# Scheduling of the output-projection matmuls on the tensor engine in the last attention trip

A Trainium2 kernel in raw Bass, reviewed for correctness before it was run.

## The reference

~~~python
import numpy as np
import jax
import jax.numpy as jnp
def _softmax(x, axis=-1):
    return jax.nn.softmax(x, axis=axis)
def _gelu(x):
    return jax.nn.gelu(x, approximate=True)
def _silu(x):
    return jax.nn.silu(x)
def _sigmoid(x):
    return jax.nn.sigmoid(x)
def _layernorm(x, axis=-1, eps=1e-05):
    m = jnp.mean(x, axis=axis, keepdims=True)
    v = jnp.var(x, axis=axis, keepdims=True)
    return (x - m) / jnp.sqrt(v + eps)
def _scatter_add(tgt, idx, src, axis=0):
    return tgt.at[idx].add(src)
def _segment_sum(src, seg, n):
    return jax.ops.segment_sum(src, seg, n)
kernel_name = 'mk_adaln_d1_jaxref_r2_d6423a'
def setup_inputs(seed: int=0):
    np.random.seed(seed)
    _w = jnp.asarray
    def _L0_attn_setup():
        import jax, jax.numpy as jnp
        import numpy as np
        EMBED = 512
        EXPAND = 128
        B, T = (4, 1024)
        PI = 3.141592653589793
        EPS = 1e-05
        def _gla_scan(q, k, v, g):
            Bq, Tq, H, Dk = q.shape
            Dv = v.shape[-1]
            scale = Dk ** (-0.5)
            def step(S, inp):
                qt, kt, vt, gt = inp
                S = S * jnp.exp(gt)[..., None] + kt[..., None] * vt[..., None, :]
                o = jnp.einsum('bhk,bhkv->bhv', qt * scale, S)
                return (S, o)
            S0 = jnp.zeros((Bq, H, Dk, Dv), q.dtype)
            seq = tuple((jnp.moveaxis(a, 1, 0) for a in (q, k, v, g)))
            _, out = jax.lax.scan(step, S0, seq)
            return jnp.moveaxis(out, 0, 1)
        key = jax.random.key(seed)
        ks = jax.random.split(key, 8)
        std = 0.02
        return {'x': jax.random.normal(ks[0], (B, T, EMBED), jnp.float32), 'wq': jax.random.normal(ks[1], (EMBED, EMBED), jnp.float32) * std, 'wk': jax.random.normal(ks[2], (EMBED, EMBED), jnp.float32) * std, 'wv': jax.random.normal(ks[3], (EMBED, EMBED), jnp.float32) * std, 'wo': jax.random.normal(ks[4], (EMBED, EMBED), jnp.float32) * std, 'wg1': jax.random.normal(ks[5], (EMBED, EXPAND), jnp.float32) * std, 'wg2': jax.random.normal(ks[6], (EXPAND, EMBED), jnp.float32) * std, 'norm_w': jnp.ones((EMBED,), jnp.float32)}
    _L0_attn_in = _L0_attn_setup()
    def _L0_ffn_setup():
        import jax, jax.numpy as jnp
        import numpy as np
        DIM = 512
        def _reference_tuple_inner(x, W_r, W_k, W_v, mu_r, mu_k):
            B, T, C = x.shape
            x_prev = jnp.concatenate([jnp.zeros((B, 1, C), x.dtype), x[:, :-1, :]], axis=1)
            xr = mu_r * x + (1.0 - mu_r) * x_prev
            xk = mu_k * x + (1.0 - mu_k) * x_prev
            r = jax.nn.sigmoid(jnp.einsum('btc,dc->btd', xr, W_r))
            k = jnp.einsum('btc,dc->btd', xk, W_k)
            k_act = jnp.square(jax.nn.relu(k))
            out = r * jnp.einsum('btc,dc->btd', k_act, W_v)
            new_state = x[:, -1, :]
            return (out, new_state)
        key = jax.random.key(seed)
        ks = jax.random.split(key, 6)
        B, T, C = (8, 1024, DIM)
        x = jax.random.normal(ks[0], (B, T, C), dtype=jnp.float32)
        s = 1.0 / np.sqrt(C)
        W_r = jax.random.uniform(ks[1], (C, C), jnp.float32, -s, s)
        W_k = jax.random.uniform(ks[2], (C, C), jnp.float32, -s, s)
        W_v = jax.random.uniform(ks[3], (C, C), jnp.float32, -s, s)
        mu_r = jax.random.uniform(ks[4], (C,), jnp.float32)
        mu_k = jax.random.uniform(ks[5], (C,), jnp.float32)
        return {'x': x, 'W_r': W_r, 'W_k': W_k, 'W_v': W_v, 'mu_r': mu_r, 'mu_k': mu_k}
    _L0_ffn_in = _L0_ffn_setup()
    _L0_c = _w((lambda *s: np.random.randn(*s).astype(np.float32) * 0.05)(2, 512))
    _L0_wmod = _w((lambda *s: np.random.randn(*s).astype(np.float32) * 0.05)(512, 6 * 512) * 512 ** (-0.5))
    _d = {'L0_attn_x': _L0_attn_in['x'], 'L0_attn_wq': _L0_attn_in['wq'], 'L0_attn_wk': _L0_attn_in['wk'], 'L0_attn_wv': _L0_attn_in['wv'], 'L0_attn_wo': _L0_attn_in['wo'], 'L0_attn_wg1': _L0_attn_in['wg1'], 'L0_attn_wg2': _L0_attn_in['wg2'], 'L0_attn_norm_w': _L0_attn_in['norm_w'], 'L0_ffn_W_r': _L0_ffn_in['W_r'], 'L0_ffn_W_k': _L0_ffn_in['W_k'], 'L0_ffn_W_v': _L0_ffn_in['W_v'], 'L0_ffn_mu_r': _L0_ffn_in['mu_r'], 'L0_ffn_mu_k': _L0_ffn_in['mu_k'], 'L0_c': _L0_c, 'L0_wmod': _L0_wmod}
    _x0 = _d['L0_attn_x']
    _d['L0_attn_x'] = jax.random.normal(jax.random.fold_in(jax.random.key(seed), 1), (2, 4096, 512), dtype=_x0.dtype)
    del _x0
    return _d
def reference(L0_attn_x, L0_attn_wq, L0_attn_wk, L0_attn_wv, L0_attn_wo, L0_attn_wg1, L0_attn_wg2, L0_attn_norm_w, L0_ffn_W_r, L0_ffn_W_k, L0_ffn_W_v, L0_ffn_mu_r, L0_ffn_mu_k, L0_c, L0_wmod):
    def _L0_attn_ref(x, wq, wk, wv, wo, wg1, wg2, norm_w):
        import jax, jax.numpy as jnp
        import numpy as np
        EMBED = 512
        EXPAND = 128
        B, T = (4, 1024)
        PI = 3.141592653589793
        EPS = 1e-05
        def _gla_scan(q, k, v, g):
            Bq, Tq, H, Dk = q.shape
            Dv = v.shape[-1]
            scale = Dk ** (-0.5)
            def step(S, inp):
                qt, kt, vt, gt = inp
                S = S * jnp.exp(gt)[..., None] + kt[..., None] * vt[..., None, :]
                o = jnp.einsum('bhk,bhkv->bhv', qt * scale, S)
                return (S, o)
            S0 = jnp.zeros((Bq, H, Dk, Dv), q.dtype)
            seq = tuple((jnp.moveaxis(a, 1, 0) for a in (q, k, v, g)))
            _, out = jax.lax.scan(step, S0, seq)
            return jnp.moveaxis(out, 0, 1)
        Bx, Tx, E = x.shape
        d = EXPAND
        H = E // d
        q = jax.nn.silu(x @ wq)
        k = jax.nn.sigmoid(x @ wk)
        v = x @ wv
        f = 1.0 - k
        log_f = jnp.log(f)
        q4 = q.reshape(Bx, Tx, H, d)
        k4 = k.reshape(Bx, Tx, H, d)
        v4 = v.reshape(Bx, Tx, H, d)
        f4 = f.reshape(Bx, Tx, H, d)
        g4 = log_f.reshape(Bx, Tx, H, d)
        sign_f = jnp.sign(f4 - 0.5)
        theta = jnp.cumsum(sign_f, axis=1) * PI
        sin, cos = (jnp.sin(theta), jnp.cos(theta))
        qr = jnp.concatenate([q4 * cos, q4 * sin], axis=-1)
        kr = jnp.concatenate([k4 * cos, k4 * sin], axis=-1)
        g = jnp.concatenate([g4, g4], axis=-1)
        out = _gla_scan(qr, kr, v4, g)
        out = out.reshape(Bx, Tx, E)
        gate = jax.nn.sigmoid(x @ wg1 @ wg2)
        out = out * gate
        mu = jnp.mean(out, axis=-1, keepdims=True)
        var = jnp.mean(jnp.square(out - mu), axis=-1, keepdims=True)
        out = (out - mu) * jax.lax.rsqrt(var + EPS) * norm_w
        return out @ wo
    def _L0_ffn_ref(x, W_r, W_k, W_v, mu_r, mu_k):
        import jax, jax.numpy as jnp
        import numpy as np
        DIM = 512
        def _reference_tuple_inner(x, W_r, W_k, W_v, mu_r, mu_k):
            B, T, C = x.shape
            x_prev = jnp.concatenate([jnp.zeros((B, 1, C), x.dtype), x[:, :-1, :]], axis=1)
            xr = mu_r * x + (1.0 - mu_r) * x_prev
            xk = mu_k * x + (1.0 - mu_k) * x_prev
            r = jax.nn.sigmoid(jnp.einsum('btc,dc->btd', xr, W_r))
            k = jnp.einsum('btc,dc->btd', xk, W_k)
            k_act = jnp.square(jax.nn.relu(k))
            out = r * jnp.einsum('btc,dc->btd', k_act, W_v)
            new_state = x[:, -1, :]
            return (out, new_state)
        return _reference_tuple_inner(x, W_r, W_k, W_v, mu_r, mu_k)[0]
    x = L0_attn_x
    mod = (_silu(L0_c) @ L0_wmod).reshape(L0_c.shape[0], 6, 1, -1)
    sa, ca, ga, sb, cb, gb = (mod[:, 0], mod[:, 1], mod[:, 2], mod[:, 3], mod[:, 4], mod[:, 5])
    ga = (2 * (ga >= 0) - 1) * jnp.maximum(jnp.abs(ga), 0.25)
    gb = (2 * (gb >= 0) - 1) * jnp.maximum(jnp.abs(gb), 0.25)
    h = _layernorm(x, axis=-1) * (1 + ca) + sa
    x = x + ga * _L0_attn_ref(h, L0_attn_wq, L0_attn_wk, L0_attn_wv, L0_attn_wo, L0_attn_wg1, L0_attn_wg2, L0_attn_norm_w)
    h = _layernorm(x, axis=-1) * (1 + cb) + sb
    x = x + gb * _L0_ffn_ref(h, L0_ffn_W_r, L0_ffn_W_k, L0_ffn_W_v, L0_ffn_mu_r, L0_ffn_mu_k)
    return x
_drawn_inputs = setup_inputs
def setup_inputs(seed=0):
    import zlib
    import numpy as np
    out = dict(_drawn_inputs(seed))
    spreads = {'L0_attn_norm_w': (1.0, 0.6)}
    factors = {'L0_attn_wk': 4.746,
     'L0_attn_wg1': 8.0,
     'L0_attn_wg2': 8.0,
     'L0_ffn_W_r': 8.0,
     'L0_ffn_W_k': 3.065,
     'L0_ffn_W_v': 2.79,
     'L0_ffn_mu_r': 8.0,
     'L0_ffn_mu_k': 5.051}
    for name, (base, spread) in spreads.items():
        noise = np.random.default_rng([zlib.crc32(name.encode()), seed]).standard_normal(out[name].shape)
        drawn = base * np.exp(spread * noise) if base else spread * noise
        out[name] = jnp.asarray(drawn.astype(out[name].dtype))
    for name, factor in factors.items():
        out[name] = (out[name] * factor).astype(out[name].dtype)
    return out
~~~

## The kernel before

This version passed the check below.

Parts that the change does not touch are left out, as marked.

~~~python
import concourse.bass as bass
from concourse import mybir
from contextlib import ExitStack
F32 = mybir.dt.float32
F32R = mybir.dt.float32r
I32 = mybir.dt.int32
ALU = mybir.AluOpType
ACT = mybir.ActivationFunctionType
P = 128
B, T, E = 2, 4096, 512
H = 4
KT = E // P
TB = 256
NC = TB // P
NB = B * T // TB
BPB = NB // B
G = H * NC
LEVELS = [1, 2, 4, 8, 16, 32, 64]
NL = len(LEVELS) + 1
NM = 8
NU = len(LEVELS)
EPS = 1e-5
FLOOR = 0.25
QSCALE = float(2 * P) ** -0.5
XS = 4
def adaln_kernel(nc, x, wq, wk, wv, wo, wg1, wg2, norm_w, W_r, W_k, W_v, mu_r, mu_k, c, wmod, out):
    xf = x.rearrange("b t e -> (b t) e")
    of = out.rearrange("b t e -> (b t) e")
    x2d = nc.dram_tensor("x2_scratch", (B * T, E), F32, kind="Internal").ap()
    def sb(ctx, name, shape, dt=F32):
        return ctx.enter_context(nc.sbuf_tensor(name, shape, dt))
    def sem(ctx, name):
        return ctx.enter_context(nc.semaphore(name))
# ... lines 34 to 36 left out
    with ExitStack() as top:
        bank = [top.enter_context(nc.psum_tensor(f"bank{n}", [P, 512], F32)) for n in range(6)]
        lvl2 = top.enter_context(nc.psum_tensor("lvl2", [P, 1024], F32))
# ... lines 40 to 54 left out
        W = {}
# ... lines 56 to 100 left out
def setup(nc, sb, sem, wait, env):
# ... lines 102 to 104 left out
    GATES = (2, 5)
    COLS = (1, 0, 4, 3)
    ORDER = (1, 0, 2, 5, 4, 3)
    with ExitStack() as ctx:
# ... lines 109 to 136 left out
        with nc.Block() as block:
# ... lines 138 to 150 left out
            def _(act):
# ... lines 152 to 160 left out
                def high(name):
                    if name == "o":
                        act.wait_ge(wo_centred, 1)
                    else:
                        act.wait_ge(raw_in[name], 16)
                    act.copy(W[name][0][:, :, :], raw[name][:, :, :]).then_inc(hi_done, 1)
# ... lines 167 to 262 left out
            def _(pe):
# ... lines 264 to 274 left out
                def mod_cols(n):
                    pe.wait_ge(row_sb, 2 if n == 0 else 6)
                    wait(pe, mcopy, n)
                    for q in range(2):
# ... lines 279 to 300 left out
def attend(nc, sb, sem, wait, env):
# ... lines 302 to 305 left out
    with ExitStack() as ctx:
# ... lines 307 to 312 left out
        K = [sb(ctx, f"K{n}", [P, G, P]) for n in range(2)]
        f = sb(ctx, "f", [P, G, P])
        V = [sb(ctx, f"V{n}", [P, NC, E]) for n in range(2)]
# ... lines 316 to 319 left out
        A = sb(ctx, "A", [P, G, P])
        Kt = sb(ctx, "Kt", [P, NC, H, P])
        S = [sb(ctx, f"S{n}", [P, H, P]) for n in range(NC)]
# ... lines 323 to 328 left out
        mm = {n: sem(ctx, f"mm_{n}") for n in ("t1", "q", "k", "v", "g1", "gate", "lvl", "kt", "o", "ds", "t2", "wo")}
        h_full, q_sig, k_f, v_sb, g1_hi, gate_sb, kt_sb, ogt_hi, merged_act = (
            sem(ctx, n) for n in ("h_full", "q_sig", "k_f", "v_sb", "g1_hi", "gate_sb", "kt_sb", "ogt_hi", "merged_act"))
        h_hi, q_sb, qodd, f_eq, f_sb, level, merged, g1_lo, ogt_lo, s_mid, s_new, og_sb, sto_s, varo, ve_o, y_sb, s_flag = (
            sem(ctx, n) for n in ("h_hi", "q_sb", "qodd", "f_eq", "f_sb", "level", "merged", "g1_lo", "ogt_lo",
                                  "s_mid", "s_new", "og_sb", "sto_s", "varo", "ve_o", "y_sb", "s_flag"))
        rstdo, h_lo, x2_sb = (sem(ctx, n) for n in ("rstdo", "h_lo", "x2_sb"))
# ... lines 336 to 346 left out
        NEAR = [(slice(0, 4), lvl2[:, :].rearrange("p (b c) -> p b c", b=2)[:, :, 0:3 * P]),
                (slice(4, 6), bank[3][:, :].rearrange("p (b c) -> p b c", b=1)[:, :, 0:3 * P]),
                (slice(6, 8), bank[4][:, :].rearrange("p (b c) -> p b c", b=1)[:, :, 0:3 * P])]
        with nc.Block() as block:
# ... lines 351 to 409 left out
            def _(act):
# ... lines 411 to 433 left out
                def gate(n, par, ch):
                    wait(act, sto_s, 2 * (n - 1))
                    act.wait_ge(mm["gate"], 2 * n + ch + 1)
                    act.activation(og[par][:, ch, :], bank[ch][:, :], ACT.Sigmoid).then_inc(gate_sb, 1)
                def start():
                    for n, src in enumerate((env["W_r"], env["W_k"])):
# ... lines 440 to 451 left out
                def body(half, par, has_next, has_next2, has_prev):
# ... lines 453 to 463 left out
                    act.wait_ge(mm["lvl"], NL * n + 7)
                    act.wait_ge(merged, NM * (n + 1))
                    src = level_bank(6).rearrange("p (g t) -> p g t", g=G)
                    for q in range(2):
# ... lines 468 to 489 left out
            def _(dve):
# ... lines 491 to 526 left out
                def tots(par, m):
                    cnt = G * P // m
                    off = G * P - 2 * cnt
                    t = f[:, :, :].rearrange("p g t -> p (g t)") if m == 1 else Tot[:, off:off + cnt]
                    return t.rearrange("p (n two) -> p n two", two=2)
                def level_update(n, par, m, idx, has_next2):
                    nb = G * P // (2 * m)
                    t = tots(par, m)
                    if m == 1:
                        dve.wait_ge(mm["lvl"], NL * n + 2)
                        dve.wait_ge(qodd, n + 1)
                        dve.wait_ge(merged, NM * n + 1)
                        tq, tk = Q[par].rearrange("p g (n two) -> p g n two", two=2), K[par][:, :, 0::2]
                        fe = f[:, :, 0::2]
                        dve.tensor_tensor(out=tq[:, :, :, 1], in0=Qo[par], in1=fe, op=ALU.mult)
                        dve.tensor_tensor(out=tq[:, :, :, 0], in0=tq[:, :, :, 0], in1=fe, op=ALU.mult)
                        dve.tensor_tensor(out=tk, in0=tk, in1=f[:, :, 1::2], op=ALU.mult).then_inc(level, 1)
                        first_merge(0).then_inc(merged, 1)
                        diagonal(1)
                        diagonal(2).then_inc(merged, 1)
                        dve.wait_ge(merged, NM * n + 3)
                        dve.tensor_tensor(out=Tot[:, 0:G * P // 2].rearrange("p (g n) -> p g n", g=G), in0=fe, in1=f[:, :, 1::2], op=ALU.mult)
                        first_merge(1)
                        first_merge(2).then_inc(merged, 1)
                        return
                    cnt2 = G * P // (2 * m)
# ... lines 553 to 555 left out
                    if idx <= 5:
                        dve.wait_ge(merged, NM * n + idx + 2)
                    if m == 64 and has_next2:
                        dve.wait_ge(ln["stat"], n + 3)
                    dve.tensor_tensor(out=Tot[:, off2:off2 + cnt2], in0=t[:, :, 0], in1=t[:, :, 1], op=ALU.mult)
# ... lines 561 to 565 left out
                def level_merge(n, m, idx):
# ... lines 567 to 569 left out
                    msk = masks[:, idx - 1, :].rearrange("p (n m) -> p n m", m=m).unsqueeze(1).to_broadcast([P, G, nb, m])
                    dve.copy_predicated(dst, msk, src).then_inc(merged, 1)
                def diagonal(part):
                    groups, src = NEAR[part]
# ... lines 574 to 605 left out
                def body(half, par, has_next, has_next2, has_prev):
                    n = 2 * half + par
                    prev_b = (n - 1) // BPB if has_prev else 0
                    dve.wait_ge(mm["lvl"], NL * n + 1)
                    wait(dve, sto_s, 2 * n)
                    wait(dve, mm["o"], 2 * n)
                    wait(dve, merged_act, 2 * n)
                    diagonal(0).then_inc(merged, 1)
                    if has_prev:
                        gated_var(n - 1)
                    for idx, m in enumerate(LEVELS, 1):
                        level_update(n, par, m, idx, has_next2)
                        if m == 1 and has_prev:
                            ogt_low(n - 1, 0)
                            ogt_low(n - 1, 1)
                        if 1 < m <= 16:
                            level_merge(n, m, idx)
                        if has_next and m in (2, 4):
                            q_silu(n + 1, 1 - par, m // 4)
                        if has_next and m in (8, 16):
                            f_signed(n + 1, 1 - par, m // 16)
                        if has_next and m == 16:
                            q_odd(n + 1, 1 - par)
                        if has_next2 and m == 32:
                            ln_stats(dve, ln, n + 2, half + 1, par)
                        if has_next2 and m == 64:
                            ln_var(dve, ln, n + 2)
                    if has_next2:
                        dve.wait_ge(mm["t1"], 2 * (n + 2))
                        ln_apply(dve, ln, n + 2)
                    if has_next:
                        g1_low(n + 1)
                    if has_prev:
                        wo_scale(n - 1, 0, prev_b)
                    def gated(ch):
                        dve.wait_ge(mm["o"], 2 * n + ch + 1)
                        dve.wait_ge(gate_sb, 2 * n + ch + 1)
                        bk = bank[2]
                        dve.tensor_tensor(out=og[par][:, ch, :], in0=bk[:, :], in1=og[par][:, ch, :], op=ALU.mult).then_inc(og_sb, 1)
                    def gated_stats(ch):
                        dve.wait_ge(og_sb, 2 * n + ch + 1)
                        dve.bn_stats(sto[:, ch, :], og[par][:, ch, :]).then_inc(sto_s, 1)
                    gated(0)
                    dve.wait_ge(mm["ds"], 2 * n + 1)
                    dve.wait_ge(level, NU * (n + 1))
                    wait(dve, s_flag, n)
                    tot = Tot[:, G * P - 2 * G:G * P - G].rearrange("p (h c) -> p h c", c=NC)
                    for h in range(H):
                        last = dve.scalar_tensor_tensor(out=S[1][:, h, :], in0=S[0][:, h, :], scalar=tot[:, h, 0:1],
                                                        in1=bank[3][:, h * P:(h + 1) * P], op0=ALU.mult, op1=ALU.add)
                    last.then_inc(s_mid, 1)
                    dve.wait_ge(mm["ds"], 2 * n + 2)
                    dve.wait_ge(s_mid, n + 1)
                    for h in range(H):
                        last = dve.scalar_tensor_tensor(out=S[0][:, h, :], in0=S[1][:, h, :], scalar=tot[:, h, 1:2],
                                                        in1=bank[4][:, h * P:(h + 1) * P], op0=ALU.mult, op1=ALU.add)
                    last.then_inc(s_new, 1)
                    dve.wait_ge(s_new, n + 1)
                    dve.tensor_scalar(S[0][:, :, :], S[0][:, :, :], flags[:, bass.ds(n + 1, 1)], None, ALU.mult).then_inc(s_flag, 1)
                    gated_stats(0)
                    if has_next2:
                        h_high(n + 2)
                    if has_prev:
                        wo_scale(n - 1, 1, prev_b)
                    gated(1)
                    gated_stats(1)
                run(dve, start, body)
                dve.wait_ge(sto_s, 2 * NB)
                gated_var(NB - 1)
                for ch in range(NC):
                    ogt_low(NB - 1, ch)
                ln_stats(dve, ln2, 0, 0, 0)
                dve.wait_ge(ln2["stat"], 1)
                ln_var(dve, ln2, 0)
                dve.wait_ge(mm["t1"], 2 * NB)
                ln_apply(dve, ln2, 0)
                for ch in range(NC):
                    wo_scale(NB - 1, ch, B - 1)
            @block.tensor
            def _(pe):
                def product(dst, lhs, rhs, steps):
                    terms = [(a, b, s) for s in range(steps) for a, b in ((0, 0), (0, 1), (1, 0))]
                    for t, (a, b, s) in enumerate(terms):
                        last = pe.matmul(dst, lhs(a, s), rhs(b, s), start=(t == 0), stop=(t == len(terms) - 1))
                    return last
                def t1(n):
                    pe.wait_ge(ln["xn_ready"], n + 1)
                    for k in range(KT):
                        for ch in range(NC):
                            col = (k % 2) * TB + ch * P
                            last = pe.transpose(bank[5 - 5 * (k // 2)][:, col:col + P], xn[:, ch, k * P:(k + 1) * P], ident[:, :])
                        if k % 2:
                            last.then_inc(mm["t1"], 1)
                def rows_of(name, pair, first, key):
                    for o in range(2):
                        h = 2 * pair + o
                        last = product(bank[first + pair][:, o * TB:(o + 1) * TB],
                                       lambda a, s: W[name][a][:, s, h * P:(h + 1) * P], lambda b, s: hT[b][:, s, :], KT)
                    last.then_inc(mm[key], 1)
                def v_rows(ch):
                    product(bank[ch][:, :], lambda a, s: hT[a][:, s, ch * P:(ch + 1) * P],
                            lambda b, s: W["v"][b][:, s, :], KT).then_inc(mm["v"], 1)
                def g1_rows():
                    product(bank[2][:, 0:TB], lambda a, s: W["g1"][a][:, s, :], lambda b, s: hT[b][:, s, :], KT).then_inc(mm["g1"], 1)
                def gate_rows(ch):
                    product(bank[ch][:, :], lambda a, s: g1[a][:, ch * P:(ch + 1) * P],
                            lambda b, s: W["g2"][b][:, s, :], 1).then_inc(mm["gate"], 1)
                def t2(n, par, ch):
                    pe.wait_ge(og_sb, 2 * n + ch + 1)
                    for k in range(KT):
                        last = pe.transpose(bank[ch][:, k * P:(k + 1) * P], og[par][:, ch, k * P:(k + 1) * P], ident[:, :])
                    last.then_inc(mm["t2"], 1)
                def wo_rows(n, ch):
                    pe.wait_ge(ogt_lo, 2 * n + ch + 1)
                    product(bank[3 - 2 * ch][:, :], lambda a, s: ogT[a][:, ch, s, :],
                            lambda b, s: W["o"][b][:, s, :], KT).then_inc(mm["wo"], 1)
                def start():
                    t1(0)
                    pe.wait_ge(h_lo, 1)
                    for pair in range(2):
                        rows_of("q", pair, 2, "q")
                    pe.wait_ge(h_full, 4)
                    for pair in range(2):
                        rows_of("k", pair, 4, "k")
                    for ch in range(NC):
                        v_rows(ch)
                    pe.wait_ge(q_sb, 1)
                    g1_rows()
                    pe.wait_ge(g1_lo, 1)
                    pe.wait_ge(v_sb, 2)
                    for ch in range(NC):
                        gate_rows(ch)
                    pe.wait_ge(k_f, 2)
                    pe.wait_ge(gate_sb, 1)
                    t1(1)
                def body(half, par, has_next, has_next2, has_prev):
                    n = 2 * half + par
                    q, k = Q[par], K[par]
                    def level_product(idx):
                        m = LEVELS[idx - 1]
                        pe.wait_ge(level, NU * n + idx - 1)
                        pe.wait_ge(merged, NM * n + (2 if idx <= 3 else idx + 1))
                        dst = level_bank(idx)
                        for g in range(G):
                            if m <= 16:
                                for b in range(2):
                                    part = dst[64 * b:64 * b + 64, g * 64 + 32 * b:g * 64 + 32 * b + 32]
                                    tokens = slice(64 * b, 64 * b + 64)
                                    rhs = q[:, g, tokens].rearrange("p (n two m) -> p n two m", two=2, m=m)[:, :, 1, :]
                                    last = pe.matmul(part.rearrange("p (n m) -> p n m", m=m), k[:, g, tokens], rhs,
                                                     start=True, stop=True)
                            elif m == 32:
                                for b in range(2):
                                    last = pe.matmul(dst[64 * b:64 * b + 32, g * 64 + 32 * b:g * 64 + 32 * b + 32],
                                                     k[:, g, 64 * b:64 * b + 32], q[:, g, 64 * b + 32:64 * b + 64], start=True, stop=True)
                            else:
                                last = pe.matmul(dst[0:64, g * 64:(g + 1) * 64], k[:, g, 0:64], q[:, g, 64:128], start=True, stop=True)
                        last.then_inc(mm["lvl"], 1)
                    pe.wait_ge(q_sb, 2 * (n + 1))
                    pe.wait_ge(k_f, 2 * (n + 1))
                    pe.wait_ge(qodd, n + 1)
                    wait(pe, merged_act, 2 * n)
                    wait(pe, s_new, n)
                    for part, (groups, dst) in enumerate(NEAR):
                        for g in range(groups.start, groups.stop):
                            o = g - groups.start
                            last = pe.matmul(dst[:, o // 2, 3 * P // 2 * (o % 2):3 * P // 2 * (o % 2 + 1)], k[:, g, :],
                                             Qx[par][:, g, :], start=True, stop=True)
                        if part != 1:
                            last.then_inc(mm["lvl"], 1)
                    if has_prev:
                        if has_next:
                            pe.wait_ge(h_full, 4 * (n + 2))
                        t2(n - 1, 1 - par, 0)
                        wait(pe, y_sb, 2 * (n - 1))
                        t2(n - 1, 1 - par, 1)
                    if has_next:
                        pe.wait_ge(h_lo, n + 2)
                        wait(pe, og_sb, 2 * n)
                        rows_of("q", 0, 2, "q")
                    level_product(2)
                    if has_next:
                        pe.wait_ge(merged, NM * n + 4)
                        rows_of("q", 1, 2, "q")
                    else:
                        pe.wait_ge(merged, NM * n + 4)
                        wo_rows(n - 1, 0)
                    level_product(3)
                    if has_next:
                        rows_of("k", 0, 4, "k")
                    else:
                        wo_rows(n - 1, 1)
                    level_product(4)
                    if has_next:
                        pe.wait_ge(h_full, 4 * (n + 2))
                        rows_of("k", 1, 4, "k")
                    level_product(5)
                    if has_next:
                        pe.wait_ge(gate_sb, 2 * (n + 1))
                        wait(pe, ogt_lo, 2 * n)
                        v_rows(0)
                    level_product(6)
                    if has_next:
                        v_rows(1)
                    level_product(7)
                    if has_next:
                        pe.wait_ge(q_sb, 2 * (n + 2))
                        g1_rows()
                    if has_prev and has_next:
                        wait(pe, s_mid, n)
                        wo_rows(n - 1, 0)
                    pe.wait_ge(level, NU * (n + 1))
                    if has_next:
                        pe.wait_ge(k_f, 2 * (n + 2))
                    for ch in range(NC):
                        for h in range(H):
                            last = pe.transpose(bank[4 + ch][:, h * P:(h + 1) * P], k[:, h * NC + ch, :], ident[:, :])
                        last.then_inc(mm["kt"], 1)
                    if has_next:
                        pe.wait_ge(g1_lo, n + 2)
                        for ch in range(NC):
                            pe.wait_ge(v_sb, 2 * (n + 1) + ch + 1)
                            gate_rows(ch)
                    def output(ch):
                        for h in range(H):
                            g = h * NC + ch
                            pe.matmul(bank[2][:, h * P:(h + 1) * P], q[:, g, :], S[ch][:, h, :], start=True, stop=False)
                            last = pe.matmul(bank[2][:, h * P:(h + 1) * P], A[:, g, :], V[par][:, ch, h * P:(h + 1) * P],
                                             start=False, stop=True)
                        last.then_inc(mm["o"], 1)
                    pe.wait_ge(merged_act, 2 * (n + 1))
                    wait(pe, s_flag, n)
                    pe.wait_ge(v_sb, 2 * (n + 1))
                    if has_next:
                        pe.wait_ge(g1_lo, n + 2)
                    output(0)
                    if has_prev:
                        pe.wait_ge(y_sb, 2 * (n - 1) + 1)
                    elif has_next:
                        pe.wait_ge(q_sb, 2 * (n + 2))
                    for ch in range(NC):
                        pe.wait_ge(kt_sb, 2 * n + ch + 1)
                        if ch == 1:
                            pe.wait_ge(kt_sb, 2 * n + 1)
                        for h in range(H):
                            last = pe.matmul(bank[3 + ch][:, h * P:(h + 1) * P], Kt[:, ch, h, :], V[par][:, ch, h * P:(h + 1) * P],
                                             start=True, stop=True)
                        last.then_inc(mm["ds"], 1)
                    if has_next2:
                        pe.wait_ge(kt_sb, 2 * (n + 1))
                        pe.wait_ge(gate_sb, 2 * (n + 1) + 1)
                        t1(n + 2)
                    if has_prev and has_next:
                        pe.wait_ge(gate_sb, 2 * (n + 2))
                        wo_rows(n - 1, 1)
                    pe.wait_ge(s_mid, n + 1)
                    pe.wait_ge(og_sb, 2 * n + 1)
                    output(1)
                run(pe, start, body)
                pe.wait_ge(y_sb, 2 * (NB - 1))
                for ch in range(NC):
                    t2(NB - 1, (NB - 1) % 2, ch)
                for ch in range(NC):
                    pe.wait_ge(s_mid, NB)
                    if ch == 1:
                        pe.wait_ge(ogt_lo, 2 * NB)
                    wo_rows(NB - 1, ch)
def ffn(nc, sb, sem, wait, env):
    ident, flags, mhalf = (env[n] for n in ("ident", "flags", "mhalf"))
    gab, scl, sft, x2d, of = (env[n] for n in ("gab", "scl", "sft", "x2d", "of"))
    bank8 = env["bank"] + env["lbank"]
    ffn_raw, w_in = env["ffn_raw"], env["w_in"]
    mur, muk = (env["vec"][:, (B + n) * KT:(B + n + 1) * KT] for n in (1, 2))
    KK, TT, RR, FV = bank8[0:2], bank8[2:4], bank8[4:6], bank8[6:8]
    with ExitStack() as ctx:
        W = {n: [sb(ctx, f"f{n}_{part}", [P, KT, E], F32R) for part in ("hi", "lo")] for n in "rkv"}
        raw = {"r": ffn_raw[0], "k": ffn_raw[1], "v": sb(ctx, "v_raw", [P, KT, E])}
        v_in = sem(ctx, "v_in")
        TURNS = [(name, u) for name in "krv" for u in range(KT)]
        TURN_BANK = [bank8[n] for n in (0, 1, 6, 7, 4, 5, 6, 7, 6, 7, 6, 7)]
        ln, x2_out, xs, xn = (env[n] for n in ("ln2", "x2_out", "xs", "xn"))
        tick = sb(ctx, "ftick", [P, 1])
        ticked = sem(ctx, "fticked")
        h2 = sb(ctx, "h2", [P, KT, TB + 1])
        dd = sb(ctx, "dd", [P, KT, TB])
        xk32 = sb(ctx, "xk32", [P, KT, TB])
        xr32 = sb(ctx, "xr32", [P, KT, TB])
        xk = [sb(ctx, f"xk_{part}", [P, KT, TB], F32R) for part in ("hi", "lo")]
        xr = [sb(ctx, f"xr_{part}", [P, KT, TB], F32R) for part in ("hi", "lo")]
        rl = sb(ctx, "rl", [P, KT, TB])
        ka = [sb(ctx, f"ka_{part}", [P, KT, TB], F32R) for part in ("hi", "lo")]
        r = sb(ctx, "r", [P, NC, E])
        x_out = [sem(ctx, f"fx_out{n}") for n in range(2)]
        wt, wt_hi, wt_lo = sem(ctx, "wt"), sem(ctx, "wt_hi"), sem(ctx, "wt_lo")
        mm = {n: sem(ctx, f"fmm_{n}") for n in ("t", "k", "r", "v")}
        relu, ka_hi, h_sb, r_sig, xk_hi, xr_hi = (sem(ctx, n) for n in ("relu", "ka_hi", "h_sb", "r_sig", "xk_hi", "xr_hi"))
        halo, diff, xk_f, xr_f, xk_lo, xr_lo, sq, ka_lo, rv = (
            sem(ctx, n) for n in ("halo", "diff", "xk_f", "xr_f", "xk_lo", "xr_lo", "sq", "ka_lo", "rv"))
        r_gb, x3 = (sem(ctx, n) for n in ("r_gb", "x3"))
        def run(eng, start, body):
            start()
            body(0, 0, True, True, False)
            body(0, 1, True, True, True)
            with eng.Fori(1, NB // 2 - 1) as half:
                body(half, 0, True, True, True)
                body(half, 1, True, True, True)
            body(NB // 2 - 1, 0, True, False, True)
            body(NB // 2 - 1, 1, False, False, True)
        with nc.Block() as block:
            @block.sync
            def _(sp):
                def store(n, par):
                    wait(sp, x3, 2 * (n + 1))
                    sp.dma_start(of[rows(n), :].rearrange("(c p) e -> p c e", p=P),
                                 xs[:, slot(n), :].rearrange("p a (c e) -> p (a c) e", c=NC)).then_inc(x_out[par], 16)
                def start():
                    for q in range(2):
                        sp.wait_ge(x2_out[q], 16 * (NB // 2))
                def body(half, par, has_next, has_next2, has_prev):
                    n = 2 * half + par
                    if has_next2:
                        wait(sp, x_out[par], 16 * half)
                        sp.wait_ge(ln["stat"], n + 1)
                        ln_load(sp, ln, x2d, n + 2, par)
                    if has_prev:
                        store(n - 1, 1 - par)
                run(sp, start, body)
                store(NB - 1, (NB - 1) % 2)
                for q in range(2):
                    sp.wait_ge(x_out[q], 16 * (NB // 2))
            @block.gpsimd
            def _(pool):
                def carry(ticks):
                    wait(pool, ticked, ticks)
                    pool.tensor_tensor(out=tick[:, :], in0=mhalf[:, 0:1], in1=mhalf[:, 0:1], op=ALU.mult).then_inc(ticked, 1)
                def start():
                    ln_rstd(pool, ln, mhalf, 1)
                def body(half, par, has_next, has_next2, has_prev):
                    n = 2 * half + par
                    if has_next2:
                        ln_rstd(pool, ln, mhalf, n + 2)
                    for ch in range(NC):
                        pool.wait_ge(r_sig, 2 * n + ch + 1)
                        carry(4 * n + ch)
                        pool.tensor_tensor(out=r[:, ch, :], in0=r[:, ch, :],
                                           in1=gab[:, bass.ds(n // BPB + B, 1), :].rearrange("p a e -> p (a e)"),
                                           op=ALU.mult).then_inc(r_gb, 1)
                    for ch in range(NC):
                        pool.wait_ge(rv, 2 * n + ch + 1)
                        carry(4 * n + 2 + ch)
                        pool.tensor_tensor(out=chunk(ln, n, ch), in0=chunk(ln, n, ch), in1=r[:, ch, :], op=ALU.add).then_inc(x3, 1)
                run(pool, start, body)
            @block.scalar
            def _(act):
                def h_affine(n):
                    wait(act, halo, n + 1)
                    for k in range(KT):
                        if k % 2 == 0:
                            act.wait_ge(mm["t"], 2 * n + k // 2 + 1)
                        last = act.activation(h2[:, k, 1:TB + 1], TT[k // 2][:, (k % 2) * TB:(k % 2 + 1) * TB], ACT.Identity,
                                              scale=scl[1][:, bass.ds(n, 1), k], bias=sft[1][:, bass.ds(n, 1), k])
                    last.then_inc(h_sb, 1)
                def high(n, name):
                    ready, used, part, full, done = ((xk_f, "k", xk, xk32, xk_hi) if name == "k" else
                                                     (xr_f, "r", xr, xr32, xr_hi))
                    act.wait_ge(ready, n + 1)
                    wait(act, mm[used], 2 * n)
                    act.copy(part[0][:, :, :], full[:, :, :]).then_inc(done, 1)
                def weights_high(turns):
                    for t in turns:
                        name, u = TURNS[t]
                        act.wait_ge(wt, t + 1)
                        act.copy(W[name][0][:, u, :], TURN_BANK[t][:, :]).then_inc(wt_hi, 1)
                def start():
                    act.dma_start(raw["v"][:, :, :], env["W_v"].rearrange("(k p) n -> p k n", p=P)).then_inc(v_in, 16)
                    h_affine(0)
                    weights_high(range(0, 4))
                    high(0, "k")
                    weights_high(range(4, 8))
                    high(0, "r")
                def body(half, par, has_next, has_next2, has_prev):
                    n = 2 * half + par
                    for pair in range(2):
                        act.wait_ge(mm["k"], 2 * n + pair + 1)
                        wait(act, ka_lo, 2 * n)
                        act.activation(rl[:, 2 * pair:2 * pair + 2, :].rearrange("p k t -> p (k t)"), KK[pair][:, :],
                                       ACT.Relu).then_inc(relu, 1)
                    if not has_prev:
                        weights_high(range(8, 10))
                    for pair in range(2):
                        act.wait_ge(sq, 2 * n + pair + 1)
                        wait(act, mm["v"], 2 * n)
                        act.copy(ka[0][:, 2 * pair:2 * pair + 2, :], rl[:, 2 * pair:2 * pair + 2, :]).then_inc(ka_hi, 1)
                    if has_next:
                        h_affine(n + 1)
                    if not has_prev:
                        weights_high(range(10, 12))
                    for ch in range(NC):
                        act.wait_ge(mm["r"], 2 * n + ch + 1)
                        wait(act, x3, 2 * n)
                        act.activation(r[:, ch, :], RR[ch][:, :], ACT.Sigmoid).then_inc(r_sig, 1)
                    if has_next:
                        high(n + 1, "k")
                        high(n + 1, "r")
                run(act, start, body)
            @block.vector
            def _(dve):
                def shift(n, name):
                    if name == "k":
                        dve.wait_ge(h_sb, n + 1)
                        dve.tensor_tensor(out=dd[:, :, :], in0=h2[:, :, 1:TB + 1], in1=h2[:, :, 0:TB], op=ALU.subtract).then_inc(diff, 1)
                        dve.wait_ge(diff, n + 1)
                    dst, mu, s = (xk32, muk, xk_f) if name == "k" else (xr32, mur, xr_f)
                    for k in range(KT):
                        last = dve.scalar_tensor_tensor(out=dst[:, k, :], in0=dd[:, k, :], scalar=mu[:, k:k + 1],
                                                        in1=h2[:, k, 0:TB], op0=ALU.mult, op1=ALU.add)
                    last.then_inc(s, 1)
                    if name == "r":
                        dve.wait_ge(xr_f, n + 1)
                        dve.tensor_scalar(h2[:, :, 0:1], h2[:, :, TB:TB + 1], flags[:, bass.ds(n + 1, 1)], None,
                                          ALU.mult).then_inc(halo, 1)
                def low(n, name):
                    part, full, hi_s, lo_s = (xk, xk32, xk_hi, xk_lo) if name == "k" else (xr, xr32, xr_hi, xr_lo)
                    dve.wait_ge(hi_s, n + 1)
                    dve.tensor_tensor(out=part[1][:, :, :], in0=full[:, :, :], in1=part[0][:, :, :].bitcast(F32),
                                      op=ALU.subtract).then_inc(lo_s, 1)
                def weights_low(turns):
                    for t in turns:
                        name, u = TURNS[t]
                        hi, lo = W[name]
                        dve.wait_ge(wt_hi, t + 1)
                        dve.tensor_tensor(out=lo[:, u, :], in0=TURN_BANK[t][:, :], in1=hi[:, u, :].bitcast(F32),
                                          op=ALU.subtract).then_inc(wt_lo, 1)
                def start():
# ... lines 1040 to 1144 left out
_INS = ['L0_attn_x', 'L0_attn_wq', 'L0_attn_wk', 'L0_attn_wv', 'L0_attn_wo', 'L0_attn_wg1', 'L0_attn_wg2', 'L0_attn_norm_w',
        'L0_ffn_W_r', 'L0_ffn_W_k', 'L0_ffn_W_v', 'L0_ffn_mu_r', 'L0_ffn_mu_k', 'L0_c', 'L0_wmod']
def kernel(**inputs):
# ... lines 1148 to 1153 left out
    for name in _INS:
        a = _np.ascontiguousarray(inputs[name])
        arrays[f"in_{name}"] = a
        args.append(nc.dram_tensor(f"in_{name}", a.shape, _mybir.dt.from_np(a.dtype), kind="ExternalInput").ap())
    args.append(nc.dram_tensor("out_0", (B, T, E), _mybir.dt.float32, kind="ExternalOutput").ap())
# ... lines 1159 to 1162 left out
~~~

## The change

The tensor-engine body treated its last trip specially: with no next block to project, it issued both halves of the previous block's output projection early, between the level products. This version drops that special case. Every trip with a previous block now issues `wo_rows(n - 1, 0)` after `level_product(7)` and `wo_rows(n - 1, 1)` after the state products. The wait on the next block's gate is kept only where a next block exists.

~~~diff
--- before.py
+++ after.py
@@ -786,16 +786,11 @@
                     level_product(2)
                     if has_next:
                         pe.wait_ge(merged, NM * n + 4)
                         rows_of("q", 1, 2, "q")
-                    else:
-                        pe.wait_ge(merged, NM * n + 4)
-                        wo_rows(n - 1, 0)
                     level_product(3)
                     if has_next:
                         rows_of("k", 0, 4, "k")
-                    else:
-                        wo_rows(n - 1, 1)
                     level_product(4)
                     if has_next:
                         pe.wait_ge(h_full, 4 * (n + 2))
                         rows_of("k", 1, 4, "k")
@@ -810,9 +805,9 @@
                     level_product(7)
                     if has_next:
                         pe.wait_ge(q_sb, 2 * (n + 2))
                         g1_rows()
-                    if has_prev and has_next:
+                    if has_prev:
                         wait(pe, s_mid, n)
                         wo_rows(n - 1, 0)
                     pe.wait_ge(level, NU * (n + 1))
                     if has_next:
@@ -854,10 +849,11 @@
                     if has_next2:
                         pe.wait_ge(kt_sb, 2 * (n + 1))
                         pe.wait_ge(gate_sb, 2 * (n + 1) + 1)
                         t1(n + 2)
-                    if has_prev and has_next:
-                        pe.wait_ge(gate_sb, 2 * (n + 2))
+                    if has_prev:
+                        if has_next:
+                            pe.wait_ge(gate_sb, 2 * (n + 2))
                         wo_rows(n - 1, 1)
                     pe.wait_ge(s_mid, n + 1)
                     pe.wait_ge(og_sb, 2 * n + 1)
                     output(1)
~~~

## The check

The check is the build for the chip, then a run in the instruction-level simulator with its race detector on. The run must end, and the outputs must be finite and agree with the reference within bounds. The ways it can end:

A. it passes
B. a data race: two accesses to the same memory (SBUF, PSUM or DRAM) that nothing orders, a PSUM bank conflict among them
C. a semaphore race: a wait that different increments can meet, or an increment or clear that is not ordered with a wait and can change what the wait sees
D. deadlock or hang: instructions wait on each other for ever, whether the build finds the cycle, the simulator stops, or the run times out
E. NaN or inf turns up in an output or on the way
F. wrong values: finite, but they differ from the reference by more than the check allows
G. a read of memory that was never written or still holds another tile's data, or an access out of bounds
H. the build refuses the kernel: no space, an operand or instruction that the hardware rules do not allow, or a check of the builder such as low-precision accumulation
I. the chip stops the program with an error

## The review, before the run

Only trips with `has_next` false change. With B·T/TB = 8192/256, NB is 32. The old `else` branch used `n - 1` without a guard, so the affected trip has a previous block. The trip examined is n = 31.

**Removed wait and level_product(3).** The old branch held `pe.wait_ge(merged, NM * n + 4)` ahead of `level_product(3)`. That product now has only its own wait on `merged`, `merged >= 8n+2`. DVE raises `merged` in this order: `diagonal(0)`, `first_merge(0)`, `diagonal(2)`, `first_merge(2)`, then four level merges. NEAR part 0 covers both halves of `lvl2`, and its two readers are the first two increments. The later waits (8n+5 for product 4, 8n+6 for product 5) fit two alternating `lvl2` halves. The +4 protects bank 3, where `rows_of("q", 1, ...)` or the old `wo_rows` wrote. `level_bank` itself is not shown.

**Bank 3, the first half.** `wo_rows(n-1, 0)` writes `bank[3 - 2 * ch]`, which is bank 3.
- Earlier content is NEAR part 1, read by `diagonal(1)` and `first_merge(1)`. `level_product(7)` has already waited for `merged >= 8n+8`, beyond the fourth increment.
- The state product of n-1 is covered by `wait(pe, s_mid, n)` and by the earlier `s_new` wait.
- The next writer is the state product of n. It waits for `y_sb >= 2(n-1)+1`, which is `wo_scale(n-1, 0)` having read the bank.

**Bank 1, the second half.** This place deserves the least trust, because the `gate_sb` wait is skipped here.
- No `v_rows` or `gate_rows` for block 32 exists, so no gate read of bank 1 is pending.
- The gate of block 31 was written in trip 30, and that trip waited for `gate_sb >= 64` before its own `wo_rows`.
- The last writer in trip 31 is `t2(30, ..., 1)`. Its readers are closed by `ogt_lo >= 62` inside `wo_rows`.
- Keeping `gate_sb >= 2*(n+2)` = 66 in this trip would probably have hung, since only 64 gate increments are expected. It stays under `if has_next`.

**Deadlock.**
- DVE raises all seven `level` increments before `wo_scale(n-1, 0)`. PE issues `wo_rows(n-1, 0)` before waiting for `level >= 7(n+1)`, so neither holds the other.
- PE then waits for `y_sb >= 61`, which DVE supplies before `gated(0)`.
- DVE takes `mm["o"] >= 63` and both `mm["ds"]` counts, then `wo_scale(n-1, 1)`. PE issues that projection after the state products, needing only `ogt_lo >= 62`, which DVE raised right after the m = 1 update.
- PE's next waits, `s_mid >= 32` and `og_sb >= 63`, come from DVE work placed before `wo_scale(n-1, 1)`. DVE's `gated(1)` follows `output(1)`. There is no cycle.
- Ordinary trips already use this order with the same DVE body. Some ACT, pool and sync bodies are hidden, so a special case there is a small residual risk.

**ogT reuse in the tail.** The late `wo_rows(30, 1)` reads `ogT` shortly before block 31 overwrites it. PE waits for `y_sb >= 62` before `t2(31)`. That value means `wo_scale(30, 1)` finished, hence the projection finished. ACT's copy needs `t2`. DVE's `ogt_low(31)` follows its own `wo_scale(30, 1)`. Both writers are ordered after the read.

**Counts.** `wo_rows(30, 0)` and `wo_rows(30, 1)` each run once and in the same order, so `mm["wo"]` ends at 64 as before. `y_sb` is met in order: 61, 62, then the tail. Neither is raised by a second engine as far as the code shows.

**PSUM collisions and accumulation.** The PSUM page of the Trainium skill forbids two engines on one bank and quadrant at once. During the moved matmuls, the shown ACT and DVE readers use banks 2, 4, 5 or `lvl2`, or bank 3 while the second call writes bank 1, or are fenced as above. Each projection fills a bank by itself with `start` on its first term, and no other group is open there.

**Numerics, shapes, space.** The same matmuls run on the same operands. No buffer is added and no slice changes.

Chances: A 94%, B 2%, C 0.5%, D 2%, E 0.2%, F 0.6%, G 0.3%, H 0.3%, I 0.1%.

Forecast: A

## The result

The version passed the check.

## Which parts matter

Each of these was run through the same check:

- the change without its part at lines 790 to 792 (from `else:`) of the kernel before: failed with a data race ("PsumBankConflict: PSUM bank conflict (core 0): DVE READ(bank3) and the earlier PE WRITE(bank3) both use PSUM bank 3, partitions 0-31, and nothing orders them: the earlier instruction is PE instruction #9769 and engine DVE is only synchronized with PE instructions through #9765. Two engines may not access one 2048-byte PSUM bank within the same 32-partition quadrant at the same time, reads included and whether or not their bytes overlap (here partitions 0-127 on PE and 0-127 on DVE): the bank is one single-ported RAM per partition and the hardware does no")
- the change without its part at lines 796 to 797 (from `else:`) of the kernel before: failed with a data race ("PsumBankConflict: PSUM bank conflict (core 0): DVE READ(bank3) and the earlier PE WRITE(bank3) both use PSUM bank 3, partitions 0-31, and nothing orders them: the earlier instruction is PE instruction #9769 and engine DVE is only synchronized with PE instructions through #9765. Two engines may not access one 2048-byte PSUM bank within the same 32-partition quadrant at the same time, reads included and whether or not their bytes overlap (here partitions 0-127 on PE and 0-127 on DVE): the bank is one single-ported RAM per partition and the hardware does no")
- the change without its part at lines 858 to 859 (from `if has_prev and has_next:`) of the kernel before: deadlocked ("DeadlockException: Deadlock detected! / simulate(): machine quiescent with 7 timeline(s) still parked — deadlock: /   core 0 I-1838: parked on SemWait { wait: SyncWait { sync_type: semaphore, id: 160, ant_name: Some("mm_wo"), wait_mode: sem_ge_imm, wait_value: Some(62), wait_reg: None }, receive_overhead_ns: 11 }")

## Why

The change holds because each half of the projection is still issued exactly once in the last trip, in the same order, and `mm["wo"]` steps in time with its readers. NB is 32, so trip n = 31 is the only one with `has_next` false. Trips 1 to 30 each issue `wo_rows(n - 1, 0)` and `wo_rows(n - 1, 1)`, so the count is 60 on entry. The two moved calls make it 61 and 62, and the tail makes it 64.

**The call after level 7.** The edit to `if has_prev:` adds this issue, and the first deleted `else:` removes the early one. With that early call kept, block 30's half 0 is issued twice, and the count runs one ahead. The run failed with a PSUM bank conflict on bank 3, a DVE read against an earlier PE write.

With only the other early call kept, `wo_rows(n - 1, 1)` runs first and supplies 61 before bank 3 has been written for half 0. That run failed with the same message. Half 0 goes to bank 3 by `bank[3 - 2 * ch]`.

The body of `wo_scale` is left out, but the 62 in the deadlock message fits a wait of 2·30 + ch + 1. A 61 that arrives early then lets `wo_scale(n - 1, 0, prev_b)` read bank 3 while the late call writes it. The tail is a second candidate: the count would already be 63 when block 31's half 0 is due. The message does not say which read it caught.

**The call after the state products.** Without the edit that drops `has_next` from its condition, the last trip never issues half 1, and the count stops at 61.
- In DVE order, `wo_scale(n - 1, 1, prev_b)` stands before `gated(1)`.
- In PE order, the next projection stands in the tail, behind `pe.wait_ge(y_sb, 2 * (NB - 1))`, which asks for 62.
- By its place in the code, DVE waits for the 62nd `mm["wo"]`, and PE cannot give it until DVE has finished that same `wo_scale`.

The run parked on `mm_wo` with a wait value of 62, as this predicts. The printed text does not name the engine.

**Bank 3 in the kept version.** `level_product(7)` waits for `merged` at 8n + 8, past the last DVE read of the NEAR part in that bank. `wait(pe, s_mid, n)` covers the previous state read. The state product that overwrites the bank waits for `pe.wait_ge(y_sb, 2 * (n - 1) + 1)`. The removed `pe.wait_ge(merged, NM * n + 4)` guarded an early write to bank 3 that no longer exists, and the run passed without it in front of `level_product(3)`.

**Bank 1.** `pe.wait_ge(ogt_lo, 2 * n + ch + 1)`, called with block 30 and ch 1, asks for 62. That closes the readers of the transpose written there. The tail transpose into bank 1 comes after `y_sb` at 62.

**The gate wait.** `gate` adds one per half, so `gate_sb` ends at 64. `2 * (n + 2)` is 66 in trip 31, so leaving the wait outside `if has_next:` would hang (not run). Leaving out the edit at the level 7 call is not run either. By the code PE would stop at `y_sb` 61, with `wo_scale(n - 1, 0, prev_b)` still waiting for its projection.

The evidence does not show the bodies of `wo_scale`, `ogt_low` and the ACT copy into `ogT`. Their part in the order is inferred from names, counts and the pass.

## On a chip

No chip run is shown, so time and numeric error on a chip stay open. The PSUM page of the Trainium skill says that two engines on one bank and quadrant at the same time raise an error and can return wrong data. The simulator's detector reported that hazard in two partial versions and not in this one.

## The review in hindsight

The forecast was right. The deciding step is under Counts: "`wo_rows(30, 0)` and `wo_rows(30, 1)` each run once and in the same order, so `mm["wo"]` ends at 64 as before." All three runs with a part left out break exactly that: two issue a half twice, and one never issues it.

The review also rightly saw that the `gate_sb` wait of 66 has to stay out of the last trip. It matched the removed `merged` wait to bank 3, and it walked the PE and DVE order through `y_sb` 61 and 62.

Its emphasis lay elsewhere. It named bank 1 as the place that "deserves the least trust", while the partial versions failed on bank 3 and on the `mm["wo"]` count. It gave the count one short paragraph and did not say how an extra or missing issue would show itself. That did not affect the conclusion.

## What to carry to other kernels

When work moves from a special last trip into the common path, count its issues in that trip: the new call must appear and the old one must go, in the same edit. An extra issue runs the semaphore ahead, so a reader can start before its own data is written or while the repeated issue rewrites it, which surfaced here as a PSUM bank conflict. A missing issue can leave a reader waiting for a count that never comes, as it did here, where the next issue stood behind that reader. Check each wait that travels with the code against the final value its semaphore can reach.
